# A change to a kernel

A Trainium2 kernel in raw Bass. Each change is traced through the code before it is run; then its result is given, and at the end why.

## The inputs

From the reference program:

~~~python
kernel_name = 'mk_gnn_preln_d1_gnn_r64_c80b62'
~~~

The reference program's inputs, by name, type and shape:

~~~text
x: float32 [50000, 128]
src: int32 [12500]
dst: int32 [12500]
edge_attr_3: float32 [12500, 3]
edge_attr_32: float32 [12500, 32]
edge_attr_5: float32 [12500, 5]
L0_gnn_w_rs: float32 [32, 128]
L0_gnn_w_rp: float32 [32, 128]
L0_gnn_w_rd: float32 [32, 128]
L0_gnn_w_pp: float32 [128, 256]
L0_gnn_w_pd: float32 [128, 256]
L0_gnn_res_w1: float32 [5, 128, 128]
L0_gnn_res_b1: float32 [5, 128]
L0_gnn_res_w2: float32 [5, 128, 128]
L0_gnn_res_b2: float32 [5, 128]
L0_gnn_res_wout: float32 [5, 128, 128]
~~~

## The kernel

This version passes the check below. Parts that the changes do not touch are left out, as marked.

~~~python
import concourse.bass as bass
from concourse import mybir
from contextlib import ExitStack
class Step:
    def __init__(self, i, c, unroll, total):
        if isinstance(i, int):
            i, c = 0, i * unroll + c
        self.i, self.c, self.unroll, self.total = i, c, unroll, total
        self.peeled = isinstance(i, int)
        self.part = self.done = self.place = None
    def live(self, lag=0):
        return not self.peeled or 0 <= self.c - lag < self.total
    def has(self, lag):
        return not self.peeled or self.c - lag >= 0
    def n(self, lag=0):
        return self.i * self.unroll + (self.c - lag)
    def slot(self, lag=0):
        return (self.c - lag) % self.unroll
    def uses(self, lag=0):
        return self.i + (self.c - lag) // self.unroll + 1
def alone(eng, passed):
    eng.sem_inc(passed, 1)
def run_steps(eng, body, unroll, total, first, last_lag, ahead, parts=(), beside=None):
# ... lines 24 to 28 left out
    for n, count in enumerate([*parts, left] if left else parts):
        if beside:
            beside.before(n)
        with eng.Fori(begin, begin + count) as i:
            for c in range(unroll):
                step = Step(i, c, unroll, total)
                step.part, step.done, step.place = n, i - begin, c
# ... lines 36 to 39 left out
class Beside:
    def __init__(self, passes, picks, before, during=None):
        self.passes, self.picks, self.before, self.during = passes, picks, before, during
    def __call__(self, k, j):
        if k.part in self.passes and j < self.picks[k.place]:
            self.during(k, j)
def gnn_kernel(nc, x, src, dst, attr3, attr32, attr5, w_rs, w_rp, w_rd, w_pp, w_pd,
# ... lines 47 to 51 left out
    P = 128
    N, F = x.shape
    E = src.shape[0]
    NRBF, NP3, ND5, NMLP = attr32.shape[1], attr3.shape[1], attr5.shape[1], w1.shape[0]
    EPS = 1e-5
    TB = 4
    BLOCK = TB * P
    NB = -(-N // BLOCK)
# ... lines 60 to 62 left out
    T = SORT_ITERATIONS * PER
    SORT_PARTS = [1, SORT_ITERATIONS - 1, 1, SORT_ITERATIONS]
    BURST = PER
    FULL_P = E // T
    assert T <= 256
    REST = E - FULL_P * T
    V = 5
# ... lines 70 to 77 stand in the diff
    LOW = 256
    xb_view = lambda row, dram: dram[row, :].rearrange("(p t) f -> p t f", t=TB)
    ctx = ExitStack()
    with ctx:
        def sb(name, shape, dt=fp32):
            return ctx.enter_context(nc.sbuf_tensor(name, shape, dt))
        def sem(name):
            return ctx.enter_context(nc.semaphore(name))
        by_low = nc.dram_tensor("edges_by_low", [P * T, W], fp32, kind="Internal").ap()
        by_src = nc.dram_tensor("edges_by_src", [SRC_ROWS, W], fp32, kind="Internal").ap()
        ysum = nc.dram_tensor("node_sums", [N + P, F], fp32, kind="Internal").ap()
        ident = sb("ident", [P, P])
        ident_h = sb("ident_h", [P, P], bf16)
        before_h = sb("before_h", [P, P], bf16)
        ones_h = sb("ones_h", [P, P], bf16)
        digits_h = sb("digits_h", [P, LOW], bf16)
        column = sb("column", [P, LOW])
# ... lines 95 to 105 stand in the diff
        b1_sb = sb("b1_sb", [P, NMLP])
        b2_sb = sb("b2_sb", [P, NMLP])
        wr_sb = sb("wr_sb", [KT, 3, F])
        wpp_sb = sb("wpp_sb", [P, 2 * F])
        wpd_sb = sb("wpd_sb", [P, 2 * F])
        zeros = sb("zeros", [P, 4 * F])
        psum = [ctx.enter_context(nc.psum_tensor(f"bank{i}", [P, 512], fp32)) for i in range(8)]
        xin = sb("xin", [P, 4, TB, F])
        yin = sb("yin", [P, 4, TB, F])
        xn = sb("xn", [P, 4, TB, F])
# ... lines 116 to 119 left out
        hT = sb("hT", [P, 4, BLOCK])
        s1 = sb("s1", [P, 4, BLOCK])
        s2 = sb("s2", [P, 4, BLOCK])
        h2 = sb("h2", [P, 4, BLOCK])
        s3 = sb("s3", [P, 4, BLOCK])
        rowout = sb("rowout", [P, 4, TB, F])
# ... lines 126 to 130 left out
        pay = psb("pay", [P, T, W])
        st_src = psb("st_src", [P, T], i32)
        st_dst = psb("st_dst", [P, T], i32)
        st3 = psb("st3", [P, T, NP3])
        st5 = psb("st5", [P, T, ND5])
        st32 = psb("st32", [P, T, NRBF])
# ... lines 137 to 146 left out
        leaving = psb("leaving", [P, PER, W])
        padrow = psb("padrow", [P, 3, W])
        leadrow = psb("leadrow", [1, W])
        s_w = psem("weights_in")
# ... lines 151 to 154 left out
        s_pay = psem("payload_made")
# ... lines 156 to 170 left out
        at = P * T + 1
# ... lines 172 to 178 left out
        def load_parts(dram, tile, eng, s, per):
            n = 0
            cut = FULL_P // 16 * 16
            flat = dram.rearrange("e c -> (e c)") if len(dram.shape) == 2 else dram
            for lo, hi, size in ((0, cut, T), (cut, FULL_P, T), (FULL_P, FULL_P + 1, REST)):
                if hi > lo and size:
                    first = lo * T * per
                    eng.dma_start(tile[lo:hi, 0:size * per],
                                  flat[first:first + (hi - lo) * size * per].rearrange("(p c) -> p c", p=hi - lo)).then_inc(s, 16)
# ... lines 188 to 190 left out
        with nc.Block() as block:
            @block.sync
            def _(sp):
                sp.dma_start(w1_sb[:, :, :], w1.rearrange("m k n -> k m n")).then_inc(s_w, 16)
                sp.dma_start(w2_sb[:, :, :], w2.rearrange("m k n -> k m n")).then_inc(s_w, 16)
                sp.dma_start(wo_sb[:, :, :], wout.rearrange("m k n -> k m n")).then_inc(s_w, 16)
                for m in range(NMLP):
                    sp.dma_start(b1_sb[:, m:m + 1], b1[m:m + 1, :].rearrange("o k -> k o")).then_inc(s_w, 16)
                    sp.dma_start(b2_sb[:, m:m + 1], b2[m:m + 1, :].rearrange("o k -> k o")).then_inc(s_w, 16)
                sp.dma_start(wpp_sb[:, :], w_pp).then_inc(s_w, 16)
                sp.dma_start(wpd_sb[:, :], w_pd).then_inc(s_w, 16)
                sp.wait_ge(s_staged, 1)
# ... lines 203 to 217 stand in the diff
                nc.gpsimd.memset(st_dst[:, :], 0)
                nc.gpsimd.memset(st3[:, :, :], 0.0)
                nc.gpsimd.memset(st5[:, :, :], 0.0)
                nc.gpsimd.memset(st32[:, :, :], 0.0)
                nc.gpsimd.memset(zeros[:, :], 0.0)
                nc.gpsimd.memset(padrow[:, :, :], 0.0)
                nc.gpsimd.memset(leadrow[:, :], 0.0)
                nc.gpsimd.memset(wr_sb[:, :, :], 0.0).then_inc(s_cst, 1)
# ... lines 226 to 230 left out
                nc.gpsimd.iota(part[:, :], [[0, 1]], base=0, channel_multiplier=1,
                               allow_small_or_imprecise_dtypes=True)
                nc.gpsimd.memset(neghalf[:, :], -0.5)
                nc.gpsimd.memset(ones_h[:, :], 1.0).then_inc(s_cst, 1)
                nc.gpsimd.memset(onehot[:, T:T + 1, :], 0.0)
                nc.gpsimd.memset(pay[:, :, :], 0.0).then_inc(s_cst, 1)
            @block.vector
            def _(dve):
# ... lines 239 to 241 left out
                    ins.then_inc(s_dve, 1)
                    dve.wait_ge(s_dve, n_chain[0])
                dve.wait_ge(s_cst, 2)
                nc.vector.tensor_copy(digits_h[:, :], column[:, :])
                nc.vector.tensor_scalar(ident_h[:, :], column[:, 0:P], part[:, 0:1], None, ALU.is_equal)
# ... lines 247 to 262 stand in the diff
                self.passes = {0: (0, 0), 1: (0, 1), 3: (1, 0)}
                self.n_chain = 0
                self.sync = Beside(self.passes, PICKS, self.sync_before)
                self.gpsimd = Beside(self.passes, PICKS, self.gpsimd_before, self.gpsimd_during)
                self.scalar = Beside(self.passes, PICKS, self.scalar_before, self.scalar_during)
                self.vector = Beside(self.passes, PICKS, self.vector_before, self.vector_during)
                self.tensor = Beside(self.passes, PICKS, self.tensor_before, self.tensor_during)
            def at(self, k, j):
                n, done = self.passes[k.part]
                return n, k.done + done, sum(PICKS[:k.place]) + j
            def sync_before(self, part):
                if part == 3:
                    for s in s_scat:
                        nc.sync.wait_ge(s, 16 * SORT_ITERATIONS)
                    nc.sync.dma_start(pay[:, :, :], by_low.rearrange("(p t) w -> p t w", t=T)).then_inc(s_back, 16)
            def scalar_before(self, part):
                if part == 0:
                    act = nc.scalar
                    act.wait_ge(s_cst, 3)
# ... lines 282 to 288 stand in the diff
            def scalar_during(self, k, j):
                n, i, slot = self.at(k, j)
                act = nc.scalar
                if k.part:
                    act.wait_ge(s_scat[slot], (i + n * SORT_ITERATIONS) * 16)
                nc.scalar.copy(leaving[:, slot, :], pay[:, i * PER + slot, :]).then_inc(s_leave, 1)
            def gpsimd_before(self, part):
                if part == 3:
                    nc.gpsimd.wait_ge(s_init, 16 * (2 + len(groups)))
            def gpsimd_during(self, k, j):
# ... lines 299 to 301 left out
                alone(nc.gpsimd, s_alone)
                nc.gpsimd.wait_ge(s_leave, t + (n * T + 1))
                alone(nc.gpsimd, s_alone)
# ... lines 305 to 314 left out
                nc.vector.wait_ge(s_dig, self.n_chain)
            def vector_before(self, part):
                if part not in (0, 3):
                    return
                n, dve = self.passes[part][0], nc.vector
# ... lines 320 to 326 stand in the diff
                else:
                    dve.wait_ge(s_back, 16)
                    self.link(nc.vector.tensor_single_scalar(digit_i[:, :], pay[:, :, 0].bitcast(i32), LOW.bit_length() - 1,
                                                        op=ALU.arith_shift_right))
                self.link(nc.vector.tensor_copy(digit_f[:, :], digit_i[:, :]))
                with dve.Fori(0, T // BURST) as i:
                    for c in range(BURST):
                        t = i * BURST + c
                        last = nc.vector.tensor_scalar(onehot[:, t, :], digits_h[:, :], digit_f[:, bass.ds(t, 1)], None, ALU.is_equal)
                    last.then_inc(s_oh, 1)
# ... lines 337 to 340 left out
                self.link(nc.vector.tensor_tensor_scan(upto[:, :], total[:, :], zeros[:, 0:LOW], 0.0, ALU.add, ALU.add))
                nc.vector.tensor_tensor(base[:, :], upto[:, :], total[:, :], ALU.subtract).then_inc(s_base, 1)
            def vector_during(self, k, j):
# ... lines 344 to 347 left out
                nc.vector.scalar_tensor_tensor(
                    out=picked[:, q, :], in0=psum[4 + q][:, 0:LOW], scalar=1.0, in1=onehot[:, t, :],
                    op0=ALU.mult, op1=ALU.mult, accum_out=rank_f[:, q:q + 1]).then_inc(s_pick, 1)
            def ranks(self, k, j):
                if k.part not in self.passes or j >= PICKS[k.place]:
# ... lines 353 to 356 left out
                if k.part:
                    dve.wait_ge(s_scat[slot], (i + n * SORT_ITERATIONS) * 16)
                nc.vector.tensor_scalar(rank_i[:, slot:slot + 1], rank_f[:, q:q + 1], float(n), None, ALU.add).then_inc(s_rank, 1)
            def tensor_before(self, part):
                if part not in (0, 3):
                    return
                n, pe = self.passes[part][0], nc.tensor
# ... lines 364 to 374 left out
                for t in range(T - BURST, T):
                    last = count(t, False)
                last.then_inc(s_cnt, 1)
                pe.wait_ge(s_counts, n + 1)
                for bank, lhsT in ((4, before_h), (5, before_h), (6, ones_h)):
                    last = nc.tensor.matmul(psum[bank][:, 0:LOW], lhsT[:, :], counts_h[:, :], start=True, **start)
                last.then_inc(s_cnt, 1)
                pe.wait_ge(s_base, n + 1)
                nc.tensor.matmul(psum[4][:, 0:LOW], ident[:, :], base[:, :], start=False, **start).then_inc(s_seed, 1)
                nc.tensor.matmul(psum[5][:, 0:LOW], ident[:, :], base[:, :], start=False, **start)
# ... lines 385 to 393 left out
        def rows_of(k):
            def at(lag):
                if k.peeled and k.c - lag == NB - 1:
                    return bass.ds(N - BLOCK, BLOCK)
                return bass.ds(k.n(lag) * BLOCK, BLOCK)
            return at
        def node_phase(final, sort=None):
# ... lines 401 to 404 left out
            with ExitStack() as own:
# ... lines 406 to 411 left out
                xT_done, hT_done, s1_done, a_done, s2_done = (psem(s) for s in ("xT_done", "hT_done", "s1_done", "a_done", "s2_done"))
                b_done, h2_done, s3_done, o_done, row_done = (psem(s) for s in ("b_done", "h2_done", "s3_done", "o_done", "row_done"))
                passed = psem("waits_passed")
                def steps(eng, body, between=None):
                    run_steps(eng, body, 4, NB, LAG + 4, LAG, AHEAD, SORT_PARTS if sort else [], between)
                with nc.Block() as block:
# ... lines 418 to 427 left out
                    def _(sp):
                        def load_x(k, lag):
                            if k.live(lag):
                                at, s = rows_of(k)(lag), k.slot(lag)
                                if k.has(lag + 4):
                                    sp.wait_ge(row_done if final else norm_done, k.n(lag + 3))
                                    alone(sp, passed)
                                sp.dma_start(xin[:, s, :, :], xb_view(at, x)).then_inc(x_in[s], 16)
                        def load_y(k, lag):
                            if k.live(lag):
                                at, s = rows_of(k)(lag), k.slot(lag)
                                if k.has(lag + 4):
                                    sp.wait_ge(xT_done, k.n(lag + 3))
                                    alone(sp, passed)
                                sp.dma_start(yin[:, s, :, :], xb_view(at, ysum)).then_inc(y_in[s], 16)
# ... lines 443 to 455 left out
                        for b in range(max(NB - 4, 0), NB):
                            sp.wait_ge(stored[b % 4], 16 * (b // 4 + 1))
                    if not final:
                        @block.gpsimd
                        def _(pool):
                            def body(k):
                                sort.gpsimd(k, 0)
                                sort.gpsimd(k, 1)
                                if k.live(-3):
# ... lines 465 to 469 left out
                                    nc.gpsimd.tensor_tensor(rstd[:, s, :], ve[:, s, :], neghalf[:, :], ALU.pow).then_inc(rstd_done, 1)
# ... lines 471 to 476 left out
                    def _(dve):
                        def stats_of(k, lag):
                            if k.live(lag):
                                s = k.slot(lag)
                                dve.wait_ge(x_in[s], k.uses(lag) * 16)
                                for j in range(TB):
                                    last = nc.vector.bn_stats(stats[:, s, j, :], xin[:, s, j, :])
                                last.then_inc(st_done, 1)
                        def aggregate(k, lag):
                            if k.live(lag):
# ... lines 487 to 489 left out
                                for j in range(TB):
                                    last = nc.vector.bn_aggr(mv[:, s, j, :], stats[:, s, j, :])
                                last.then_inc(mv_done, 1)
                        def normalise(k, lag):
                            if k.live(lag):
                                s = k.slot(lag)
                                dve.wait_ge(rstd_done, k.n(lag - 1))
                                for j in range(TB):
                                    last = nc.vector.tensor_scalar(xn[:, s, j, :], xin[:, s, j, :], mv[:, s, j, 0:1],
                                                                   rstd[:, s, j:j + 1], ALU.subtract, ALU.mult)
                                last.then_inc(norm_done, 1)
                        def body(k):
# ... lines 502 to 507 left out
                            if final and k.live():
                                dve.wait_ge(xT_done, k.n(-1))
                                if k.has(4):
                                    dve.wait_ge(s1_done, k.n(3))
                                nc.vector.tensor_copy(hT[:, s, :], psum[0][:, :]).then_inc(hT_done, 1)
# ... lines 513 to 519 left out
                            if k.live(2):
                                q = k.slot(2)
                                dve.wait_ge(b_done, k.n(1))
                                dve.wait_ge(hT_done, k.n(1))
# ... lines 524 to 542 left out
                    def _(act):
                        def relu(k):
                            if k.live():
                                s = k.slot()
                                act.wait_ge(xT_done, k.n(-1))
                                if k.has(4):
                                    act.wait_ge(h2_done, k.n(3))
                                nc.scalar.activation(hT[:, s, :], psum[0][:, :], ACT.Relu).then_inc(hT_done, 1)
                        def silu1(k):
                            if k.live():
                                s = k.slot()
                                act.wait_ge(hT_done, k.n(-1))
                                if k.has(4):
                                    act.wait_ge(a_done, k.n(3))
                                nc.scalar.activation(s1[:, s, :], hT[:, s, :], ACT.Silu).then_inc(s1_done, 1)
# ... lines 558 to 571 left out
                        def rows_out(k):
                            if k.live(LAG):
# ... lines 574 to 577 left out
                                nc.scalar.copy(rowout[:, s, :, :].rearrange("p t f -> p (t f)"), psum[3][:, :]).then_inc(row_done, 1)
# ... lines 579 to 597 left out
                    def _(pe):
                        def body(k):
                            if k.live():
# ... lines 601 to 605 left out
                                if k.has(1):
                                    pe.wait_ge(hT_done, k.n(0))
                                for j in range(TB):
                                    last = nc.tensor.transpose(psum[0][:, j * P:(j + 1) * P], (yin if final else xn)[:, s, j, :], ident[:, :])
                                last.then_inc(xT_done, 1)
                            if sort:
                                beside(k, 0)
                            if k.live(1):
                                s = k.slot(1)
                                pe.wait_ge(s1_done, k.n(0))
                                if k.has(2):
# ... lines 617 to 620 left out
                            if k.live(2):
                                s = k.slot(2)
                                pe.wait_ge(s2_done, k.n(1))
                                if k.has(3):
                                    pe.wait_ge(h2_done, k.n(2))
                                nc.tensor.matmul(psum[2][:, :], w2_sb[:, m, :], s2[:, s, :], start=True, stop=True).then_inc(b_done, 1)
                            if k.live(3):
                                s = k.slot(3)
                                pe.wait_ge(s3_done, k.n(2))
                                if k.has(4):
                                    pe.wait_ge(row_done, k.n(3))
                                for j in range(TB):
                                    last = nc.tensor.matmul(psum[3][:, j * P:(j + 1) * P], s3[:, s, j * P:(j + 1) * P], wo_sb[:, m, :],
                                                            start=True, stop=True)
                                last.then_inc(o_done, 1)
# ... lines 636 to 641 left out
        edge_phase(nc, locals())
        node_phase(True)
def edge_phase(nc, env):
    fp32, i32 = mybir.dt.float32, mybir.dt.int32
    ALU = mybir.AluOpType
# ... lines 647 to 660 stand in the diff
    srcf = sb("srcf", [P, U, TB])
    nxtf = sb("nxtf", [P, U, TB])
    ends = sb("ends", [P, U, TB])
# ... lines 664 to 678 stand in the diff
    SRC_T, GRAM, S_CARRY = BANK_SEG[:, 0:P], BANK_SEG[:, P:3 * P], BANK_SEG[0:V, 3 * P:4 * P]
    BANK_T, BANK_U = BANK_TU[:, 0:2 * F], BANK_TU[:, 3 * F:4 * F]
    def tiles(dram_rows):
        return dram_rows.rearrange("(t r) w -> r t w", r=R)
    with ExitStack() as own:
        def sem(nm):
            return own.enter_context(nc.semaphore("e_" + nm))
        nxt_clear = sem("nxt_cleared")
        rows_in = [sem(f"edge_rows_in{i}") for i in range(U)]
        x_in = [sem(f"gathered{i}") for i in range(U)]
# ... lines 689 to 695 stand in the diff
            sem(s) for s in ("seg_in_psum", "ab_in_psum", "ab_done", "ab_carried", "same_done", "gram_done", "last_weights_done", "carry_done", "sums_carried"))
        t_done, prod_done, sum1_done, sum_done, u_ps, u_done = (
            sem(s) for s in ("t_done", "prod_done", "sum1_done", "sum_done", "u_in_psum", "u_done"))
        passed = sem("waits_passed")
        def steps(eng, body):
            run_steps(eng, body, U, G, U + 1, 2, 1)
        def nm(k, lag, m, plus=0):
            return k.n(lag) * 3 + (m + plus)
        def nt(k, j, plus=0):
            return k.n(1) * TB + (j + plus)
# ... lines 706 to 709 left out
        with nc.Block() as block:
            @block.sync
            def _(sp):
                sp.wait_ge(nxt_clear, 1)
                def load(k, lag):
# ... lines 715 to 717 left out
                    if k.has(lag + U):
                        sp.wait_ge(c_done, k.n(lag + U - 1) * TB)
                        alone(sp, passed)
                        sp.wait_ge(row_done, k.n(lag + U - 1))
                        alone(sp, passed)
                        sp.wait_ge(x_in[s], k.uses(lag + U) * 64)
                        alone(sp, passed)
                    start = k.n(lag) * (TB * R)
                    sp.dma_start(er[V:P, s, :, :], tiles(by_src[bass.ds(start + 1, TB * R), :])).then_inc(rows_in[s], 16)
                    sp.dma_start(er[0:V, s, :, :], tiles(by_src[bass.ds(start, TB * R), :])[0].partition_broadcast(V)).then_inc(rows_in[s], 16)
                    with nc.allow_non_contiguous_dma(reason="one word of each row"):
                        sp.dma_start(nxt[V:P, s, :], tiles(by_src[bass.ds(start + 2, TB * R), 0:1])[:, :, 0].bitcast(i32),
                                     allow_slow_non_contiguous=True).then_inc(rows_in[s], 16)
                def body(k):
                    if k.peeled and k.c == 0:
                        load(k, 0)
                    load(k, -1)
                steps(sp, body)
# ... lines 736 to 752 stand in the diff
                def scale(k, lag):
                    if k.live(lag):
                        s = k.slot(lag)
                        pool.wait_ge(mv_done, k.n(lag - 1))
                        alone(pool, passed)
                        nc.gpsimd.tensor_scalar(ve[:, s, :], mv[:, s, :, 1], EPS, None, ALU.add).then_inc(ve_done, 1)
                        pool.wait_ge(ve_done, k.n(lag - 1))
                        nc.gpsimd.tensor_tensor(rstd[:, s, :], ve[:, s, :], neghalf[:, :], ALU.pow).then_inc(rstd_done, 1)
                def add_row(k, j):
                    if previous(k, j):
                        b, s = (j - 1) % TB, k.slot(1 if j else 2)
                        pool.wait_ge(u_done, nt(k, j))
                        if not first_tile(k, j, 2):
                            pool.wait_ge(added[(j - 2) % TB], (k.n(0) if j > 1 else k.n(1)) * 16)
                        alone(pool, passed)
                        nc.gpsimd.indirect_dma_start(
                            out=ysum, out_offset=bass.IndirectOffsetOnAxis(ap=row_i[:, s, b:b + 1], axis=0),
# ... lines 770 to 786 stand in the diff
                            s = k.slot(1)
                            pool.wait_ge(prod_done, nt(k, j, 1))
                            if not first_tile(k, j, 2):
                                pool.wait_ge(u_ps, nt(k, j, -1))
                            nc.gpsimd.tensor_tensor(allsum[:, j % 2, 0, :], prod[:, j % 2, 0, :], prod[:, j % 2, 1, :], ALU.add).then_inc(sum1_done, 1)
# ... lines 792 to 798 stand in the diff
                    pool.wait_ge(added[j], 16 * G)
            @block.vector
            def _(dve):
                def indices(k, lag):
                    if not k.live(lag):
# ... lines 804 to 807 left out
                    if k.has(lag + U):
                        dve.wait_ge(seg_ps, k.n(lag + U - 1) * TB)
                        dve.wait_ge(added[TB - 1], k.n(lag + U - 1) * 16)
                    nc.vector.tensor_copy(srcf[:, s, :], er[:, s, :, 0].bitcast(i32))
# ... lines 812 to 814 left out
                    nc.vector.tensor_scalar(row_f[:, s, :], srcf[:, s, :], trash[:, 0:1], is_real[:, 0:1], ALU.subtract, ALU.mult).then_inc(idx_a, 1)
                    dve.wait_ge(idx_a, n)
                    nc.vector.tensor_tensor(nxtf[:, s, :], row_f[:, s, :], ends[:, s, :], ALU.mult).then_inc(idx_b, 1)
                    dve.wait_ge(idx_b, n)
                    nc.vector.tensor_scalar(row_i[:, s, :], nxtf[:, s, :], trash[:, 0:1], None, ALU.add).then_inc(row_done, 1)
                def stats_of(k, lag):
                    if k.live(lag):
                        s = k.slot(lag)
                        dve.wait_ge(x_in[s], k.uses(lag) * 64)
                        for j in range(TB):
                            last = nc.vector.bn_stats(stats[:, s, j, :], xg[:, s, j, :])
                        last.then_inc(st_done, 1)
                        dve.wait_ge(st_done, k.n(lag - 1))
                        alone(dve, passed)
                        for j in range(TB):
                            last = nc.vector.bn_aggr(mv[:, s, j, :], stats[:, s, j, :])
                        last.then_inc(mv_done, 1)
                def normalise(k, lag):
                    if k.live(lag):
                        s = k.slot(lag)
                        dve.wait_ge(rstd_done, k.n(lag - 1))
                        if k.has(lag + U):
                            dve.wait_ge(xT_done, k.n(lag + U - 1))
                        for j in range(TB):
                            last = nc.vector.tensor_scalar(xn[:, s, j, :], xg[:, s, j, :], mv[:, s, j, 0:1],
                                                           rstd[:, s, j:j + 1], ALU.subtract, ALU.mult)
                        last.then_inc(norm_done, 1)
                def residual(k, m):
                    if k.live():
                        dve.wait_ge(b_done, nm(k, 0, m, 1))
                        if k.has(1):
# ... lines 846 to 848 left out
                def message(k, m):
                    if k.live():
# ... lines 851 to 853 left out
                        if k.has(U):
                            dve.wait_ge(ab_ps if m < 2 else sum_done, k.n(U - 1) * TB)
                            if m == 2:
                                dve.wait_ge(c_done, k.n(U - 1) * TB)
                        dest = mT[:, s, m, :] if m < 2 else msg[:, s, :, :].rearrange("p t f -> p (t f)")
                        nc.vector.tensor_tensor(dest, BANK_O[:, :], gate[:, m, :], ALU.mult).then_inc(msg_done, 1)
                def seg_masks(k, j):
                    if k.live(1):
                        s, q = k.slot(1), j % 2
                        dve.wait_ge(seg_ps, nt(k, j, 1))
                        if not first_tile(k, j, 2):
                            dve.wait_ge(u_ps, nt(k, j, -1))
                            dve.wait_ge(t_done, nt(k, j, -1))
                            dve.wait_ge(c_done, nt(k, j, -1))
                        nc.vector.tensor_scalar(same[:, q, :], SRC_T, srcf[:, s, j:j + 1], None, ALU.is_equal).then_inc(same_done, 1)
# ... lines 869 to 875 stand in the diff
                        dve.wait_ge(msg_done, k.n(0) * 3)
                        if first_tile(k, j, 1):
                            nc.vector.tensor_copy(msg[0:V, s, j, :], zeros[0:V, 0:F]).then_inc(ms_done, 1)
                        else:
                            dve.wait_ge(c_done, nt(k, j, 0))
                            nc.vector.tensor_copy(msg[0:V, s, j, :], S_CARRY).then_inc(ms_done, 1)
                def seg_prod(k, j):
                    if k.live(1):
                        q = j % 2
                        dve.wait_ge(t_done, nt(k, j, 1))
                        dve.wait_ge(ab_carried, nt(k, j, 1))
                        if not first_tile(k, j, 2):
                            dve.wait_ge(sum1_done, nt(k, j, -1))
                        nc.vector.tensor_tensor(prod[:, q, :, :], BANK_T.rearrange("p (a b) -> p a b", a=2),
                                                AB[:, q, :, :].rearrange("p (a b) f -> p a b f", b=2)[:, :, 0, :], ALU.mult).then_inc(prod_done, 1)
                def body(k):
# ... lines 892 to 896 left out
                    if k.live():
                        dve.wait_ge(xT_done, k.n(-1))
                        if k.has(1):
                            dve.wait_ge(s1_done, k.n(0))
                        nc.vector.tensor_scalar_max(hT[:, 0, :], HT_AT_G[:, :], 0.0).then_inc(hT_done, 1)
# ... lines 902 to 923 left out
            def _(act):
                def silu1(k):
                    if k.live():
                        act.wait_ge(hT_done, k.n(-1))
                        if k.has(1):
                            act.wait_ge(a_done, nm(k, 1, 2, 1))
                        nc.scalar.activation(s1[:, 0, :], hT[:, 0, :], ACT.Silu).then_inc(s1_done, 1)
                def silu2(k, m):
                    if k.live():
                        act.wait_ge(a_done, nm(k, 0, m, 1))
                        if k.has(1):
                            act.wait_ge(b_done, nm(k, 1, m, 1))
                        nc.scalar.activation(s2[:, m, :], BANK_A[:, :], ACT.Silu, bias=b1_sb[:, MLP[m]:MLP[m] + 1]).then_inc(s2_done, 1)
                def silu3(k, m):
                    if k.live():
                        act.wait_ge(h2_done, nm(k, 0, m, 1))
                        if k.has(1):
                            act.wait_ge(o_done, nm(k, 1, m, 1))
                        nc.scalar.activation(s3[:, m, :], h2[:, m, :], ACT.Silu).then_inc(s3_done, 1)
                def edges_T(k):
                    if k.live():
                        act.wait_ge(eT_ps, k.n(-1))
                        if k.has(U):
                            act.wait_ge(seg_ps, k.n(U - 1) * TB)
                        nc.scalar.copy(eT[:, k.slot(), :], HT_AT_G[0:KT, :]).then_inc(eT_done, 1)
                def gates(k, m):
                    if k.live():
# ... lines 951 to 953 left out
                        nc.scalar.copy(gate[:, m, :], HT_AT_G[:, :]).then_inc(gate_done, 1)
                def halves(k, j):
                    if k.live(1):
                        q = j % 2
                        act.wait_ge(ab_ps, nt(k, j, 1))
                        if not first_tile(k, j, 2):
                            act.wait_ge(c_done, nt(k, j, -1))
                            act.wait_ge(t_done, nt(k, j, -1))
                            act.wait_ge(prod_done, nt(k, j, -1))
                        flat = AB[:, q, :, :].rearrange("p a f -> p (a f)")
                        nc.scalar.copy(flat, BANK_AB[:, :]).then_inc(ab_done, 1)
                        act.wait_ge(ab_done, nt(k, j, 1))
                        if first_tile(k, j, 1):
                            nc.scalar.copy(flat[0:V, :], zeros[0:V, :]).then_inc(ab_carried, 1)
                        else:
                            act.wait_ge(c_done, nt(k, j, 0))
                            nc.scalar.copy(flat[0:V, :], BANK_C[0:V, :]).then_inc(ab_carried, 1)
                def sums_out(k, j):
                    if previous(k, j):
                        b = (j - 1) % TB
                        act.wait_ge(u_ps, nt(k, j))
                        if not first_tile(k, j, TB + 1):
                            act.wait_ge(added[b], (k.n(1) if j else k.n(2)) * 16)
                        nc.scalar.copy(urow[:, b, 0, :], BANK_U).then_inc(u_done, 1)
# ... lines 978 to 999 left out
            def _(pe):
                def rows_T(k):
                    if k.live():
                        pe.wait_ge(norm_done, k.n(-1))
                        if k.has(1):
                            pe.wait_ge(gate_done, nm(k, 1, 2, 1))
                        for j in range(TB):
                            last = nc.tensor.transpose(HT_AT_G[:, j * P:(j + 1) * P], xn[:, k.slot(), j, :], ident[:, :])
                        last.then_inc(xT_done, 1)
                def edges_T(k):
                    if k.live():
                        pe.wait_ge(unit_done, k.n(-1))
                        pe.wait_ge(rows_in[k.slot()], k.uses() * 48)
                        pe.wait_ge(hT_done, k.n(-1))
                        alone(pe, passed)
                        for j in range(TB):
                            last = nc.tensor.transpose(HT_AT_G[0:KT, j * P:(j + 1) * P], er[:, k.slot(), j, 2:W], ident[:, :])
                        last.then_inc(eT_ps, 1)
                def up(k, m):
                    if k.live():
                        pe.wait_ge(s1_done, k.n(-1))
                        if m or k.has(1):
                            pe.wait_ge(s2_done, nm(k, 0, m, 0))
                        nc.tensor.matmul(BANK_A[:, :], w1_sb[:, MLP[m], :], s1[:, 0, :], start=True, stop=True).then_inc(a_done, 1)
                def down(k, m):
                    if k.live():
                        pe.wait_ge(s2_done, nm(k, 0, m, 1))
                        if m or k.has(1):
                            pe.wait_ge(h2_done, nm(k, 0, m, 0))
                        nc.tensor.matmul(BANK_B[:, :], w2_sb[:, MLP[m], :], s2[:, m, :], start=True, stop=True).then_inc(b_done, 1)
                def gates(k, m):
                    if k.live():
                        pe.wait_ge(eT_done, k.n(-1))
                        if m:
                            pe.wait_ge(gate_done, nm(k, 0, m, 0))
                        if m < 2:
                            last = nc.tensor.matmul(HT_AT_G[:, :], wr_sb[:, m, :], eT[:, k.slot(), :], start=True, stop=True)
                        else:
                            for j in range(TB):
                                last = nc.tensor.matmul(HT_AT_G[:, j * P:(j + 1) * P], eT[:, k.slot(), j * P:(j + 1) * P], wr_sb[:, m, :], start=True, stop=True)
                        last.then_inc(g_ps, 1)
                def outp(k, m):
                    if k.live():
                        pe.wait_ge(s3_done, nm(k, 0, m, 1))
                        if m or k.has(1):
                            pe.wait_ge(msg_done, nm(k, 0, m, 0))
                        if m < 2:
                            last = nc.tensor.matmul(BANK_O[:, :], wo_sb[:, MLP[m], :], s3[:, m, :], start=True, stop=True)
                        else:
                            for j in range(TB):
                                last = nc.tensor.matmul(BANK_O[:, j * P:(j + 1) * P], s3[:, m, j * P:(j + 1) * P], wo_sb[:, MLP[m], :], start=True, stop=True)
                        last.then_inc(o_done, 1)
# ... lines 1052 to 1065 stand in the diff
                        pe.wait_ge(msg_done, nm(k, 1, 1, 1))
                        if not first_tile(k, j, 1):
                            pe.wait_ge(ab_done, nt(k, j, 0))
                        nc.tensor.matmul(BANK_AB[:, 0:2 * F], mT[:, s, 0, cols], wpp_sb[:, :], start=True, stop=True)
                        nc.tensor.matmul(BANK_AB[:, 2 * F:4 * F], mT[:, s, 1, cols], wpd_sb[:, :], start=True, stop=True).then_inc(ab_ps, 1)
                def carry(k, j):
                    if k.live(1):
                        s, q = k.slot(1), j % 2
                        pe.wait_ge(lastw_done, nt(k, j, 1))
# ... lines 1075 to 1083 stand in the diff
                        pe.wait_ge(gram_done, nt(k, j, 1))
                        if not first_tile(k, j, 1):
                            pe.wait_ge(u_done, nt(k, j))
                        nc.tensor.matmul(BANK_T[:, 0:F], gram[:, q, 0, :], AB[:, q, 1, :], start=True, stop=True)
                        nc.tensor.matmul(BANK_T[:, F:2 * F], gram[:, q, 1, :], AB[:, q, 3, :], start=True, stop=True).then_inc(t_done, 1)
                def sums(k, j):
                    if previous(k, j):
                        q = (j - 1) % 2
                        pe.wait_ge(sum_done, nt(k, j))
                        nc.tensor.matmul(BANK_U, same[:, q, :], allsum[:, q, 1, :], start=True, stop=True).then_inc(u_ps, 1)
# ... lines 1094 to 1130 left out
_INS = ["x", "src", "dst", "edge_attr_3", "edge_attr_32", "edge_attr_5"] + [
    _PRE + n for n in ("w_rs", "w_rp", "w_rd", "w_pp", "w_pd", "res_w1", "res_b1", "res_w2", "res_b2", "res_wout")]
# ... lines 1133 to 1147 left out
~~~

## The check

Each version is built for the chip and then run in the instruction-level simulator with its race detector on. The run must end, and the outputs must be finite and agree with the reference within bounds. A version can fail by a data race, a semaphore race, a deadlock, NaN or inf, wrong values, a read of memory that it has not written, or a refusal by the build. The simulator fills memory that was never written with NaN and refuses most reads of bytes that still belong to an earlier tile. The race detector takes semaphore waits and drains, with what follows from them, as order. Queue order serves between TensorE's matmuls and transposes, except in the row-tile case below; on another engine it does not order a compute instruction's write after an earlier compute instruction's read, whatever the distance. It also counts as data races, when nothing orders them, two engines on one PSUM bank and 32-partition quadrant, reads included; two matmuls from different row tiles of one tiling mode into one bank and quadrant; and two Pool instructions in which different Q7 cores both read or both write the same 16 partitions, the cores being counted from each operand's start partition. A wait on an engine's compute instruction covers its earlier compute instructions. Most reads of SBUF or PSUM bytes last written under another tensor's name are refused, padding included.

## Change 1, to the kernel above

~~~diff
--- before.py
+++ after.py
@@ -70,8 +70,10 @@
     R = P - V
     G = -(-(-(-E // R)) // TB)
     ROWS = G * TB * R
-    C_ONE, C_P, C_D, C_RBF = 0, V, 2 * V, 3 * V
-    KT = 3 * V + NRBF
+    C_P, C_ONE, C_RBF_A, C_D = 0, V, 2 * V, 32
+    C_RBF_B = C_D + V
+    NRBF_A = C_D - C_RBF_A
+    KT = C_RBF_B + NRBF - NRBF_A
     W = 2 + KT
     SRC_ROWS = max(ROWS + 2, P * T + 1)
     PAD = N
@@ -95,11 +97,8 @@
         part = sb("part", [P, 1])
         trash = sb("trash", [P, 1])
         is_real = sb("is_real", [P, 1])
-        mask_p = sb("mask_p", [P, 1])
-        mask_d = sb("mask_d", [P, 1])
-        ge = sb("ge", [P, 4])
         neghalf = sb("neghalf", [P, TB])
-        unit = sb("unit", [V, TB, 3 * V])
+        unit = sb("unit", [V, TB, C_RBF_B])
         w1_sb = sb("w1_sb", [P, NMLP, F])
         w2_sb = sb("w2_sb", [P, NMLP, F])
         wo_sb = sb("wo_sb", [P, NMLP, F])
@@ -203,15 +202,18 @@
                 for dram, tile, per in ((src, st_src, 1), (dst, st_dst, 1), (attr3, st3, NP3), (attr5, st5, ND5), (attr32, st32, NRBF)):
                     flat = tile[:, :] if per == 1 else tile[:, :, :].rearrange("p t c -> p (t c)")
                     n_edge_loads[0] += load_parts(dram, flat, sp, s_edges, per)
-                sp.dma_start(wr_sb[C_RBF:KT, 0, :], w_rp).then_inc(s_w, 16)
-                sp.dma_start(wr_sb[C_RBF:KT, 1, :], w_rd).then_inc(s_w, 16)
-                sp.dma_start(wr_sb[C_RBF:KT, 2, :], w_rs).then_inc(s_w, 16)
+                sp.dma_start(wr_sb[C_RBF_A:C_D, 0, :], w_rp[0:NRBF_A, :]).then_inc(s_w, 16)
+                sp.dma_start(wr_sb[C_RBF_B:KT, 0, :], w_rp[NRBF_A:NRBF, :]).then_inc(s_w, 16)
+                sp.dma_start(wr_sb[C_RBF_A:C_D, 1, :], w_rd[0:NRBF_A, :]).then_inc(s_w, 16)
+                sp.dma_start(wr_sb[C_RBF_B:KT, 1, :], w_rd[NRBF_A:NRBF, :]).then_inc(s_w, 16)
+                sp.dma_start(wr_sb[C_RBF_A:C_D, 2, :], w_rs[0:NRBF_A, :]).then_inc(s_w, 16)
+                sp.dma_start(wr_sb[C_RBF_B:KT, 2, :], w_rs[NRBF_A:NRBF, :]).then_inc(s_w, 16)
                 sp.dma_start(by_src[0:1, :], leadrow[:, :]).then_inc(s_init, 16)
                 for row, parts, each in groups:
                     sp.dma_start(by_src[row:row + parts * each, :].rearrange("(p t) w -> p t w", t=each),
                                  padrow[0:parts, 0:each, :]).then_inc(s_init, 16)
                 sp.dma_start(ysum[N:N + P, :], zeros[:, 0:F]).then_inc(s_init, 16)
-                sp.wait_ge(s_w, 16 * (8 + 2 * NMLP))
+                sp.wait_ge(s_w, 16 * (11 + 2 * NMLP))
             @block.gpsimd
             def _(pool):
                 nc.gpsimd.memset(st_src[:, :], PAD)
@@ -247,16 +249,12 @@
                 nc.vector.tensor_scalar(before_h[:, :], column[:, 0:P], part[:, 0:1], None, ALU.is_gt)
                 nc.vector.tensor_scalar(trash[:, :], part[:, :], float(N), None, ALU.add)
                 nc.vector.tensor_scalar(is_real[:, :], part[:, :], float(V), None, ALU.is_ge)
-                for n in range(3):
-                    nc.vector.tensor_scalar(ge[:, n:n + 1], part[:, :], float((n + 1) * V), None, ALU.is_ge)
                 link(nc.vector.tensor_scalar(ident[:, :], column[:, 0:P], part[:, 0:1], None, ALU.is_equal))
-                nc.vector.tensor_tensor(mask_p[:, :], ge[:, 0:1], ge[:, 1:2], ALU.subtract)
-                nc.vector.tensor_tensor(mask_d[:, :], ge[:, 1:2], ge[:, 2:3], ALU.subtract)
                 link(nc.vector.memset(unit[:, :, :], 0.0))
                 for t in range(TB):
-                    nc.vector.memset(unit[:, t, 0:1], 1.0)
-                    nc.vector.tensor_copy(unit[:, t, V:V + NP3], ident[0:V, 0:NP3])
-                    last = nc.vector.tensor_copy(unit[:, t, 2 * V:2 * V + ND5], ident[0:V, 0:ND5])
+                    nc.vector.memset(unit[:, t, C_ONE:C_ONE + 1], 1.0)
+                    nc.vector.tensor_copy(unit[:, t, C_P:C_P + NP3], ident[0:V, 0:NP3])
+                    last = nc.vector.tensor_copy(unit[:, t, C_D:C_D + ND5], ident[0:V, 0:ND5])
                 link(last)
         class Sort:
             def __init__(self):
@@ -282,7 +280,8 @@
                     act.wait_ge(s_edges, 16 * n_edge_loads[0])
                     nc.scalar.copy(pay[:, :, 2 + C_P:2 + C_P + NP3], st3[:, :, :])
                     nc.scalar.copy(pay[:, :, 2 + C_D:2 + C_D + ND5], st5[:, :, :])
-                    nc.scalar.copy(pay[:, :, 2 + C_RBF:2 + C_RBF + NRBF], st32[:, :, :]).then_inc(s_pay, 1)
+                    nc.scalar.copy(pay[:, :, 2 + C_RBF_A:2 + C_D], st32[:, :, 0:NRBF_A])
+                    nc.scalar.copy(pay[:, :, 2 + C_RBF_B:W], st32[:, :, NRBF_A:NRBF]).then_inc(s_pay, 1)
                     act.wait_ge(s_pay, 2)
                 if part == 3:
                     nc.scalar.wait_ge(s_back, 16)
@@ -320,7 +319,7 @@
                 if n == 0:
                     dve.wait_ge(s_cst, 3)
                     dve.wait_ge(s_edges, 16 * n_edge_loads[0])
-                    nc.vector.memset(pay[:, :, 2:3], 1.0)
+                    nc.vector.memset(pay[:, :, 2 + C_ONE:3 + C_ONE], 1.0)
                     nc.vector.tensor_copy(pay[:, :, 0:1].bitcast(i32), st_src[:, :].unsqueeze(2))
                     nc.vector.tensor_copy(pay[:, :, 1:2].bitcast(i32), st_dst[:, :].unsqueeze(2)).then_inc(s_pay, 1)
                     self.link(nc.vector.tensor_single_scalar(digit_i[:, :], st_src[:, :], LOW - 1, op=ALU.bitwise_and))
@@ -647,14 +646,14 @@
     ACT = mybir.ActivationFunctionType
     P, F, TB, V, R, G, KT, W, BLOCK, EPS = (env[n] for n in ("P", "F", "TB", "V", "R", "G", "KT", "W", "BLOCK", "EPS"))
     x, by_src, ysum, psum, sb = (env[n] for n in ("x", "by_src", "ysum", "psum", "sb"))
-    ident, unit, trash, is_real, mask_p, mask_d, neghalf, zeros = (
-        env[n] for n in ("ident", "unit", "trash", "is_real", "mask_p", "mask_d", "neghalf", "zeros"))
+    ident, unit, trash, is_real, neghalf, zeros = (
+        env[n] for n in ("ident", "unit", "trash", "is_real", "neghalf", "zeros"))
     w1_sb, w2_sb, wo_sb, b1_sb, b2_sb, wr_sb, wpp_sb, wpd_sb = (
         env[n] for n in ("w1_sb", "w2_sb", "wo_sb", "b1_sb", "b2_sb", "wr_sb", "wpp_sb", "wpd_sb"))
     xg, xn, stats, mv, ve, rstd, hT, s1, s2, h2, s3, urow = (
         env[n] for n in ("xin", "xn", "stats", "mv", "ve", "rstd", "hT", "s1", "s2", "h2", "s3", "rowout"))
     MLP = (2, 3, 1)
-    V3 = 3 * V
+    C_ONE, C_P, C_D, C_RBF_B = (env[n] for n in ("C_ONE", "C_P", "C_D", "C_RBF_B"))
     U = 3
     er = sb("er", [P, U, TB, W])
     nxt = sb("nxt", [P, U, TB], i32)
@@ -664,15 +663,13 @@
     row_f = sb("row_f", [P, U, TB])
     row_i = sb("row_i", [P, U, TB], i32)
     eT = sb("eT", [KT, U, BLOCK])
-    eTp = sb("eTp", [V3, U, BLOCK])
-    eTd = sb("eTd", [V3, U, BLOCK])
     gate = sb("gate", [P, 3, BLOCK])
     mT = sb("mT", [P, U, 2, BLOCK])
     msg = sb("msg", [P, U, TB, F])
     AB = sb("AB", [P, 2, 4, F])
     same = sb("same", [P, 2, P])
     gram = sb("gram", [P, 2, 2, P])
-    last_w = sb("last_w", [P, 2, V3])
+    last_w = sb("last_w", [P, 2, C_RBF_B])
     prod = sb("prod", [P, 2, 2, F])
     allsum = sb("allsum", [P, 2, 2, F])
     HT_AT_G, BANK_A, BANK_B, BANK_O, BANK_AB, BANK_SEG, BANK_C, BANK_TU = psum
@@ -689,7 +686,7 @@
         added = [sem(f"added{i}") for i in range(TB)]
         unit_done, srcf_done, idx_a, idx_b, idx_c, row_done = (sem(s) for s in ("unit_done", "srcf_done", "idx_a", "idx_b", "idx_c", "rows_done"))
         st_done, mv_done, ve_done, rstd_done, norm_done = (sem(s) for s in ("stats_done", "meanvar_done", "vareps_done", "rstd_done", "norm_done"))
-        xT_done, hT_done, s1_done, eT_ps, eT_done, eTm_done = (sem(s) for s in ("xT_done", "hT_done", "s1_done", "eT_in_psum", "eT_done", "eT_masked"))
+        xT_done, hT_done, s1_done, eT_ps, eT_done = (sem(s) for s in ("xT_done", "hT_done", "s1_done", "eT_in_psum", "eT_done"))
         a_done, s2_done, b_done, h2_done, s3_done, g_ps, gate_done, o_done, msg_done = (
             sem(s) for s in ("a_done", "s2_done", "b_done", "h2_done", "s3_done", "gate_in_psum", "gate_done", "o_done", "msg_done"))
         seg_ps, ab_ps, ab_done, ab_carried, same_done, gram_done, lastw_done, c_done, ms_done = (
@@ -736,17 +733,21 @@
             @block.gpsimd
             def _(pool):
                 nc.gpsimd.memset(nxt[:, :, :], 0).then_inc(nxt_clear, 1)
-                def gather(k, lag):
+                def carry_rows(k, lag):
                     if not k.live(lag):
                         return
                     s = k.slot(lag)
                     pool.wait_ge(rows_in[s], k.uses(lag) * 48)
                     alone(pool, passed)
-                    nc.gpsimd.tensor_copy(er[0:V, s, :, 2:2 + V3], unit[:, :, :]).then_inc(unit_done, 1)
-                    if k.has(lag + U):
+                    nc.gpsimd.tensor_copy(er[0:V, s, :, 2:2 + C_RBF_B], unit[:, :, :]).then_inc(unit_done, 1)
+                def gather(k, lag, tiles):
+                    if not k.live(lag):
+                        return
+                    s = k.slot(lag)
+                    if k.has(lag + U) and tiles[0] == 0:
                         pool.wait_ge(norm_done, k.n(lag + U - 1))
                         alone(pool, passed)
-                    for j in range(TB):
+                    for j in tiles:
                         nc.gpsimd.indirect_dma_start(
                             out=xg[:, s, j, :], out_offset=None, in_=x,
                             in_offset=bass.IndirectOffsetOnAxis(ap=er[:, s, j, 1:2].bitcast(i32), axis=0)).then_inc(x_in[s], 16)
@@ -770,17 +771,9 @@
                             in_=urow[:, b, 0, :], in_offset=None, compute_op=ALU.add).then_inc(added[b], 16)
                 def body(k):
                     if k.peeled and k.c == 0:
-                        gather(k, 0)
+                        carry_rows(k, 0)
+                        gather(k, 0, range(TB))
                         scale(k, 0)
-                    gather(k, -1)
-                    if k.live(0):
-                        s = k.slot()
-                        pool.wait_ge(eT_done, k.n(-1))
-                        if k.has(U):
-                            pool.wait_ge(seg_ps, k.n(U - 1) * TB)
-                        alone(pool, passed)
-                        nc.gpsimd.tensor_scalar(eTp[:, s, :], eT[0:V3, s, :], mask_p[0:V3, :], None, ALU.mult)
-                        nc.gpsimd.tensor_scalar(eTd[:, s, :], eT[0:V3, s, :], mask_d[0:V3, :], None, ALU.mult).then_inc(eTm_done, 1)
                     for j in range(TB):
                         add_row(k, j)
                         if k.live(1):
@@ -792,7 +785,11 @@
                             pool.wait_ge(sum1_done, nt(k, j, 1))
                             pool.wait_ge(ms_done, nt(k, j, 1))
                             nc.gpsimd.tensor_tensor(allsum[:, j % 2, 1, :], allsum[:, j % 2, 0, :], msg[:, s, j, :], ALU.add).then_inc(sum_done, 1)
-                        if j == 1:
+                        if j == 0:
+                            carry_rows(k, -1)
+                        if j < 2:
+                            gather(k, -1, (2 * j, 2 * j + 1))
+                        if j == 2:
                             scale(k, -1)
                 steps(pool, body)
                 for j in range(TB):
@@ -869,7 +866,7 @@
                         dve.wait_ge(same_done, nt(k, j, 1))
                         nc.vector.tensor_tensor(gram[:, q, :, :], GRAM.rearrange("p (a b) -> p a b", a=2),
                                                 same[:, q, :].unsqueeze(1).to_broadcast([P, 2, P]), ALU.mult).then_inc(gram_done, 1)
-                        nc.vector.tensor_scalar(last_w[:, q, :], er[:, s, j, 2:2 + V3], same[:, q, P - 1:P], None, ALU.mult).then_inc(lastw_done, 1)
+                        nc.vector.tensor_scalar(last_w[:, q, :], er[:, s, j, 2:2 + C_RBF_B], same[:, q, P - 1:P], None, ALU.mult).then_inc(lastw_done, 1)
                 def seg_carry(k, j):
                     if k.live(1):
                         s = k.slot(1)
@@ -1052,14 +1049,13 @@
                 def seg(k, j):
                     if k.live(1):
                         s, cols = k.slot(1), slice(j * P, (j + 1) * P)
-                        pe.wait_ge(eTm_done, k.n(0))
                         pe.wait_ge(row_done, k.n(0))
                         if not first_tile(k, j, 1):
                             pe.wait_ge(gram_done, nt(k, j))
                         pe.wait_ge(ms_done, nt(k, j, 1))
+                        nc.tensor.matmul(GRAM[:, 0:P], eT[C_P:C_P + V, s, cols], eT[C_P:C_P + V, s, cols], start=True, stop=True)
                         nc.tensor.transpose(SRC_T, srcf[:, s, j:j + 1].to_broadcast([P, P]), ident[:, :])
-                        nc.tensor.matmul(GRAM[:, 0:P], eTp[:, s, cols], eT[0:V3, s, cols], start=True, stop=True)
-                        nc.tensor.matmul(GRAM[:, P:2 * P], eTd[:, s, cols], eT[0:V3, s, cols], start=True, stop=True).then_inc(seg_ps, 1)
+                        nc.tensor.matmul(GRAM[:, P:2 * P], eT[C_D:C_D + V, s, cols], eT[C_D:C_D + V, s, cols], start=True, stop=True).then_inc(seg_ps, 1)
                 def halves(k, j):
                     if k.live(1):
                         s, cols = k.slot(1), slice(j * P, (j + 1) * P)
@@ -1075,9 +1071,9 @@
                         pe.wait_ge(ab_carried, nt(k, j, 1))
                         pe.wait_ge(ms_done, nt(k, j, 1))
                         flat = AB[:, q, :, :].rearrange("p a f -> p (a f)")
-                        nc.tensor.matmul(BANK_C[0:V, 0:2 * F], last_w[:, q, V:2 * V], flat[:, 0:2 * F], start=True, stop=True)
-                        nc.tensor.matmul(BANK_C[0:V, 2 * F:4 * F], last_w[:, q, 2 * V:V3], flat[:, 2 * F:4 * F], start=True, stop=True)
-                        nc.tensor.matmul(S_CARRY, last_w[:, q, 0:V], msg[:, s, j, :], start=True, stop=True).then_inc(c_done, 1)
+                        nc.tensor.matmul(BANK_C[0:V, 0:2 * F], last_w[:, q, C_P:C_P + V], flat[:, 0:2 * F], start=True, stop=True)
+                        nc.tensor.matmul(BANK_C[0:V, 2 * F:4 * F], last_w[:, q, C_D:C_D + V], flat[:, 2 * F:4 * F], start=True, stop=True)
+                        nc.tensor.matmul(S_CARRY, last_w[:, q, C_ONE:C_ONE + V], msg[:, s, j, :], start=True, stop=True).then_inc(c_done, 1)
                 def inner(k, j):
                     if k.live(1):
                         q = j % 2
~~~

### Trace

1. Hunks in order.
- Constants: C_P=0, C_ONE=5, C_RBF_A=10, C_D=32, C_RBF_B=37, NRBF_A=22. With NRBF=32, KT=47 and W=49.
- Setup tensors: `mask_p`, `mask_d` and `ge` go; `unit` is [5, TB, 37].
- Weight loads: `wr_sb` in six DMAs, final `s_w` count 11+2·NMLP.
- DVE setup: mask instructions go, `unit` columns move.
- Sort: ACT fills `pay` in four copies; DVE's column of ones moves.
- Edge phase names: `V3`, `eTp`, `eTd` and `eTm_done` go; `last_w` becomes 37 wide.
- Pool: `gather` is split into `carry_rows` and two half gathers inside the j loop; masks go; `scale` moves to j==2.
- DVE: `last_w` reads 37 columns.
- PE: the two GRAM matmuls have K=5, at partitions 0 and 32, with the transpose between; `carry` uses new columns.

2. Are the widths consistent? KT = 37+32-22 = 47, equal to the old 15+32, so W, `by_src`, `er` and `pay` keep their sizes. `wr_sb[10:32]` takes 22 rows from `[0:22]`, and `wr_sb[37:47]` takes 10 rows from `[22:32]`. The rest of `wr_sb` is zero by its memset. The DMAs stand at the same place behind `sp.wait_ge(s_staged, 1)`. Loads on `s_w`: w1, w2, wo, wpp, wpd make 5, plus 6, plus 2·NMLP, which is 11+2·NMLP.

3. Is `pay` complete? The memset clears all 49 columns and both writers wait `s_cst` 3. ACT writes 2:2+NP3, 34:34+ND5, 12:34 (22 columns) and 39:49 (10 columns). DVE writes 7:8. Nothing overlaps while NP3 and ND5 are at most V. ACT's increment sits on its last copy and DVE's on its last, so `act.wait_ge(s_pay, 2)` covers both.

4. `unit`: the memset is linked, then columns 5, 0:NP3 and 32:32+ND5 are written, disjoint, from a linked `ident`. The number of `link` calls is the same, and the removed mask instructions were read only by the removed Pool multiplies. The final link is followed by the end of setup.

5. Does copying 37 columns into `er[0:V]` destroy needed data? It zeroes columns 10 to 31 of the carry rows, which held RBF values. Those alter only the gates of rows 0 to 4. `AB` rows 0:V are replaced by `flat[0:V, :]` copies, and `msg` rows by `msg[0:V, s, j, :]` copies. Harmless, and finite.

6. Values of GRAM. Formerly mask P kept rows V:2V of the contraction; now K runs over eT rows 0:5, the P block. Rows 32:37 are the D block. `last_w` slices 0:5, 32:37 and 5:10 match P, D and ONE; columns 6:10 are zero as their counterparts were. `S_CARRY` row 0 therefore still holds the sum. The products agree with the old ones.

7. Operand rules: K=5 at start partitions 0 and 32, both operands alike. These are legal row positions in the Trainium skill's TensorE page. The outputs are 128 partitions, 128 fp32 columns, in one bank.

8. Two row tiles write BANK_SEG: P at row 0, D at row 32. The Trainium skill's PSUM page says different row tiles of one tiling mode into one bank and quadrant collide. Is there an order? The code issues P, then `nc.tensor.transpose(SRC_T, ...)` with 128 contraction rows, then D. The transpose uses the whole array, another tiling mode, so queue order serves P to transpose and transpose to D; P and D are ordered through it.

9. The next pair is D of tile t against P of tile t+1. Before P stands `pe.wait_ge(gram_done, nt(k, j))`. `gram_done` for tile t follows `same_done`, which follows `dve.wait_ge(seg_ps, nt(k, j, 1))`, the increment on D. With k=5, j=0: nt=(4·4+0)=16, the sixteen earlier tiles including group 3's last. D has completed. `S_CARRY` has K=128, so it is another mode as well. For DVE reads of this bank, `gram_done` and `ms_done` are waited before the new first matmul, just as they were before the transpose.

10. `seg` drops `eTm_done`. Who orders eT? At step k it reads group k-1. At step k-1 PE ran `gates` with `pe.wait_ge(eT_done, k.n(-1))`, count k for group k-1; that wait is earlier on the same sequencer. For reuse, ACT waits `seg_ps, k.n(U - 1) * TB`: group 3 waits 4, all of group 0. The increment on D covers P, since matmuls complete in program order.

11. Other waits lost on Pool: `eT_done` and `seg_ps`. Does anything lean on them? `er` slot reuse is ordered in `load` by `c_done`, `row_done` and `x_in`, then `rows_in`, which `carry_rows` awaits. For k=3, group 4 uses slot 1, and SP waits c_done 8, groups 0 and 1. DVE's wider `last_w` read of er precedes the carry matmul, so it is inside that count. `xg` reuse waits `norm_done, k.n(1)` when `tiles[0] == 0`; the second half is later on Pool. `ve` and `rstd` are behind it too.

12. Counts: peeled step 0 runs `carry_rows(k, 0)` and four gathers, giving unit_done 1 and x_in[0]=64. Each later group gets one unit_done and 2+2 gathers. For the last group G-1, step G-2 issues them; at step G-1 both helpers return on `live(-1)` false. The final drain steps do only tile work.

13. Could the new Pool order deadlock? At step k Pool must finish tile (k-1, 0) before carry rows and gathers 0,1, tile 1 before gathers 2,3, and tile 2 before `scale`. Tile 1 needs `prod_done` and `ms_done` from DVE. If DVE ran `stats_of(k, -1)` ahead of `seg_prod(k, 1)`, or `normalise(k, -1)` ahead of `seg_prod(k, 2)`, a cycle would close. The order in DVE's body is in left-out lines 902 to 923, so this cannot be settled.

14. The printed parts of the cycle: SP's load at step k waits groups up to k-2, none of it in step k's tile work. PE `edges_T(k)` waits `unit_done` k+1, given during step k-1. DVE `seg_prod(k, 3)` waits `sum1_done` of tile 1, which Pool reaches after gathers 0,1 and before `scale`. Nothing printed waits backwards.

15. Semaphore use on x_in: group k+1's first increment follows `rows_in`, hence SP's wait on the old 64-multiple, and `norm_done`, hence DVE's. No wait can be met by foreign increments. Space only shrinks, by `eTp` and `eTd` against 22 extra columns.

16. Weighing: values, counts and reuse close. The riskiest new access is the D matmul at row tile 32 into the bank P writes from row tile 0; the full-height transpose between them and `pe.wait_ge(gram_done, nt(k, j))` close it. The remaining doubt is a deadlock from the later gathers, resting on unseen DVE order. The forecast is a pass.

Verdict before the run: it passes the check (chance of passing: 75 in 100).

### Result

The version failed with a data race.

~~~text
PsumBankConflict: PSUM bank conflict (core 0): PE WRITE(bank5) and the earlier PE WRITE(bank5) both use PSUM bank 5, partitions 0-31, and nothing orders them: the earlier instruction is PE instruction #1623 and engine PE is only synchronized with PE instructions through #1618. PSUM collision: two Tensor Engine matmuls from different row tiles (stationary operands at SBUF partitions 0 and 32, tiling mode 32x128) write the same PSUM bank quadrant (partitions 0-127 and 0-127) without ordering. The PE array runs different row tiles of one tiling mode concurrently; on trn2 this is NRT error 1004 (PSUM_COLLISION) at 4 or more fp32 columns per matmul and silently wrong sums at 1-2 columns.
Prior Instruction I-7523 :  PE Matmult wait:S[e_sums_carried]>=1 out=[dt.float32@bank5_set+128:[[512, 128], [1, 128]]] in=[dt.float32@eT_set:[[1536, 5], [1, 128]], dt.float32@eT_set:[[1536, 5], [1, 128]]] start_tensor_calc=True stop_tensor_calc=True tile_size=(32, 128) tile_position=(0, 0) 
Current Instruction I-7525 :  PE Matmult out=[dt.float32@bank5_set+256:[[512, 128], [1, 128]]] in=[dt.float32@eT_set+49152:[[1536, 5], [1, 128]], dt.float32@eT_set+49152:[[1536, 5], [1, 128]]] start_tensor_calc=True stop_tensor_calc=True tile_size=(32, 128) tile_position=(32, 0)  update:S[e_seg_in_psum]++1
~~~

## Trying a fix

Both writes are the two GRAM matmuls in `seg`. The prior one writes `bank5_set+128` from eT rows 0 to 4, tile position (0, 0); the current one writes +256 from `eT_set+49152`, which is 32 rows of 1536, position (32, 0). Both run in mode 32x128 on partitions 0-127 of bank 5. Step 8 saw this pair and took the transpose between them for order. It is not: the P matmul is PE #1623, PE is synchronized only through #1618, and the transpose carries no semaphore. The change set this off by replacing the masked operands, both at row 0, with slices at 0 and 32. A repair can let P complete before D starts. No whole bank is spare, so a counted wait in `seg` keeps the slices. Across tiles `gram_done` already orders D before P.

~~~diff
--- before.py
+++ after.py
@@ -687,5 +687,5 @@
         unit_done, srcf_done, idx_a, idx_b, idx_c, row_done = (sem(s) for s in ("unit_done", "srcf_done", "idx_a", "idx_b", "idx_c", "rows_done"))
         st_done, mv_done, ve_done, rstd_done, norm_done = (sem(s) for s in ("stats_done", "meanvar_done", "vareps_done", "rstd_done", "norm_done"))
-        xT_done, hT_done, s1_done, eT_ps, eT_done = (sem(s) for s in ("xT_done", "hT_done", "s1_done", "eT_in_psum", "eT_done"))
+        xT_done, hT_done, s1_done, eT_ps, eT_done, gram_p_ps = (sem(s) for s in ("xT_done", "hT_done", "s1_done", "eT_in_psum", "eT_done", "gram_p_in_psum"))
         a_done, s2_done, b_done, h2_done, s3_done, g_ps, gate_done, o_done, msg_done = (
             sem(s) for s in ("a_done", "s2_done", "b_done", "h2_done", "s3_done", "gate_in_psum", "gate_done", "o_done", "msg_done"))
@@ -1054,6 +1054,7 @@
                             pe.wait_ge(gram_done, nt(k, j))
                         pe.wait_ge(ms_done, nt(k, j, 1))
-                        nc.tensor.matmul(GRAM[:, 0:P], eT[C_P:C_P + V, s, cols], eT[C_P:C_P + V, s, cols], start=True, stop=True)
+                        nc.tensor.matmul(GRAM[:, 0:P], eT[C_P:C_P + V, s, cols], eT[C_P:C_P + V, s, cols], start=True, stop=True).then_inc(gram_p_ps, 1)
                         nc.tensor.transpose(SRC_T, srcf[:, s, j:j + 1].to_broadcast([P, P]), ident[:, :])
+                        pe.wait_ge(gram_p_ps, nt(k, j, 1))
                         nc.tensor.matmul(GRAM[:, P:2 * P], eT[C_D:C_D + V, s, cols], eT[C_D:C_D + V, s, cols], start=True, stop=True).then_inc(seg_ps, 1)
                 def halves(k, j):
~~~

The wait before D counts one increment per tile, and nt(k, j, 1) is the number of tiles up to this one, so P has completed when D starts. The next increment comes after the wait in the same queue, so the semaphore cannot race. P needs nothing from D, so no cycle arises. The new semaphore takes the place of the removed `eTm_done`. What remains is a deadlock or race in Pool's new order that the first fault hid. Chance of passing: 86 in 100.

The patched version passed the check.

The run confirms that a semaphore wait between the P and D matmuls removes the race, and that no deadlock or second race stood behind it in this check; the patched version was not run on a chip. The patch cures the fault: D starts only after P of its own tile has completed. It gives up any overlap of P and D and keeps the sliced operands and Pool's new order. The printed lines show no other such pair.

## Why change 1 failed

The deciding rule stands in the check: queue order serves between TensorE's matmuls and transposes, except between two matmuls from different row tiles of one tiling mode into one bank and quadrant. The Trainium skill's PSUM page says the same of the chip: software must synchronize different row tiles that write one bank.

On the chip, the PSUM page measured error 1004 for such pairs at 4 or more fp32 columns, and here there are 128. The failing version, with its full-height transpose between the two, was not run on a chip, so whether it would collide there is unclear.

Before the change `eTp`, `eTd` and `eT[0:V3, ...]` all started at partition 0: one row tile.

The trace in hindsight. Step 8 went wrong. It found the right pair and bank, then closed it with "P and D are ordered through it". That chains two queue orders into an order between P and D, which the check withholds across row tiles: the two are still one mode with different rows, and the transpose between them gives no order. The PSUM page does say that matmuls complete in program order, but it still leaves it to software to synchronize different row tiles on one bank. In the failing version `seg` has no wait after `pe.wait_ge(ms_done, nt(k, j, 1))`, so the first tile already shows the fault. Step 16 repeats the error by naming the transpose as what closes the access.

Step 9 holds for D against the next tile's P: `gram_done` follows `seg_ps`, and the count 16 for k=5, j=0 is right. Step 2's 11 + 2·NMLP and step 12's counts also recount correctly. The deadlock doubted in step 13 did not show in the patched version, which keeps the same Pool order.

To carry over. When a change puts two matmuls in different row tiles of one tiling mode, as K of at most 32 at partitions 0 and 32 with 128 output partitions each does, and both write one PSUM bank and quadrant, look for a semaphore wait or a drain, or what follows from one, that orders the first before the second. A full-height TensorE instruction between them is not such an order for this checker.
